# A change to a kernel

A Trainium2 kernel in raw Bass for eight cores. Each change is traced through the code before it is run; then its result is given, and at the end why.

## The inputs

From the reference program:

~~~python
kernel_name = 'mk_prb_d1_jaxref_1024_c130fe'
def setup_inputs(seed: int = 0):
    np.random.seed(seed)
    _w = jnp.asarray
    def _L0_attn_setup():
        import jax, jax.numpy as jnp
        import numpy as np
        import math
        DIM = 1024
        THETA = 10000.0
        def rope_cos_sin(seq_len, dim, dtype=jnp.float32):
            inv = 1.0 / THETA ** (jnp.arange(0, dim, 2, dtype=jnp.float32) / dim)
            t = jnp.arange(seq_len, dtype=jnp.float32)
            ang = jnp.outer(t, inv)
            return (jnp.cos(ang).astype(dtype), jnp.sin(ang).astype(dtype))
        def apply_rotary(x, cos, sin):
            B, S, D = x.shape
            xr = x[..., 0::2]
            xi = x[..., 1::2]
            or_ = xr * cos - xi * sin
            oi_ = xr * sin + xi * cos
            return jnp.stack([or_, oi_], axis=-1).reshape(B, S, D)
        key = jax.random.key(seed)
        ks = jax.random.split(key, 5)
        B, S, D = (4, 2048, DIM)
        x = jax.random.normal(ks[0], (B, S, D), dtype=jnp.float32)
        s = 1.0 / math.sqrt(D)
        wq = jax.random.normal(ks[1], (D, D), dtype=jnp.float32) * s
        wk = jax.random.normal(ks[2], (D, D), dtype=jnp.float32) * s
        wv = jax.random.normal(ks[3], (D, D), dtype=jnp.float32) * s
        wo = jax.random.normal(ks[4], (D, D), dtype=jnp.float32) * s
        return {'x': x, 'wq': wq, 'wk': wk, 'wv': wv, 'wo': wo}
    _L0_attn_in = _L0_attn_setup()
    def _L0_ffn_setup():
        import jax, jax.numpy as jnp
        import numpy as np
        HIDDEN = 1024
        N_ROUTED = 16
        N_SHARED = 2
        TOP_K = 2
        MID_R = HIDDEN // 4
        MID_S = HIDDEN // 2
        key = jax.random.key(seed)
        ks = jax.random.split(key, 8)
        s = 0.02
        return {'x': jax.random.normal(ks[0], (2, 1024, HIDDEN), dtype=jnp.float32), 'router_w': jax.random.normal(ks[1], (HIDDEN, N_ROUTED), dtype=jnp.float32) * s, 'wg_r': jax.random.normal(ks[2], (N_ROUTED, HIDDEN, MID_R), dtype=jnp.float32) * s, 'wu_r': jax.random.normal(ks[3], (N_ROUTED, HIDDEN, MID_R), dtype=jnp.float32) * s, 'wd_r': jax.random.normal(ks[4], (N_ROUTED, MID_R, HIDDEN), dtype=jnp.float32) * s, 'wg_s': jax.random.normal(ks[5], (N_SHARED, HIDDEN, MID_S), dtype=jnp.float32) * s, 'wu_s': jax.random.normal(ks[6], (N_SHARED, HIDDEN, MID_S), dtype=jnp.float32) * s, 'wd_s': jax.random.normal(ks[7], (N_SHARED, MID_S, HIDDEN), dtype=jnp.float32) * s}
    _L0_ffn_in = _L0_ffn_setup()
    _d = {
        "L0_attn_x": _L0_attn_in["x"],
        "L0_attn_wq": _L0_attn_in["wq"],
        "L0_attn_wk": _L0_attn_in["wk"],
        "L0_attn_wv": _L0_attn_in["wv"],
        "L0_attn_wo": _L0_attn_in["wo"],
        "L0_ffn_router_w": _L0_ffn_in["router_w"],
        "L0_ffn_wg_r": _L0_ffn_in["wg_r"],
        "L0_ffn_wu_r": _L0_ffn_in["wu_r"],
        "L0_ffn_wd_r": _L0_ffn_in["wd_r"],
        "L0_ffn_wg_s": _L0_ffn_in["wg_s"],
        "L0_ffn_wu_s": _L0_ffn_in["wu_s"],
        "L0_ffn_wd_s": _L0_ffn_in["wd_s"],
    }
    _x0 = _d["L0_attn_x"]
    _d["L0_attn_x"] = jax.random.normal(jax.random.fold_in(jax.random.key(seed), 1), (8, 4096, 1024), dtype=_x0.dtype)
    del _x0
    return _d
~~~

## The kernel

This version passes the check below. Parts that the changes do not touch are left out, as marked.

~~~python
import math
from contextlib import ExitStack
import numpy as np
import ml_dtypes
import concourse.bass as bass
import concourse.mybir as mybir
from concourse.bass_utils import run_bass_kernel_spmd
F32 = mybir.dt.float32
BF16 = mybir.dt.bfloat16
I32 = mybir.dt.int32
AF = mybir.ActivationFunctionType
ALU = mybir.AluOpType
AX = mybir.AxisListType
BFNP = ml_dtypes.bfloat16
S = 4096
D = 1024
NCH = 8
NE = 16
MID_R = 256
NTT = S // 512
NTOK = S // 128
NRT = 2 * S // 128 + NE - 1
SCALE = 1.0 / 32.0
EPS_LN = 1e-5
EPS_RT = 1e-9
C_ZERO, C_NHALF, C_DESC, C_ROW, C_K, C_T, C_TOK, C_P = 0, 1, 2, 18, 34, 66, 145, 177
NCST = 178
XV, REG, KEEP, END = 16512, 90240, 223360, 229344
class Chain:
    def __init__(self, eng, sem):
        self.eng, self.sem, self.n = eng, sem, 0
    def step(self, inst):
        inst.then_inc(self.sem, 1)
        self.n += 1
    def hold(self):
        self.eng.wait_ge(self.sem, self.n)
def first_plan():
    p = [("N", 0), ("N", 1), ("T", 0), ("N", 2), ("T", 1), ("N", 3), ("T", 2), ("N", 4), ("T", 3),
# ... lines 39 to 65 left out
def build():
    nc = bass.Bass("TRN2", target_bir_lowering=False)
    root = ExitStack()
    def din(name, shape, dt):
        return nc.dram_tensor(name, shape, dt, kind="ExternalInput").ap()
    def dscr(name, shape, dt):
        return nc.dram_tensor(name, shape, dt).ap()
# ... lines 73 to 87 left out
    out_d = nc.dram_tensor("out", [S + 128, D], F32, kind="ExternalOutput").ap()
# ... lines 89 to 91 left out
    def sem(stack, name):
        return stack.enter_context(nc.semaphore(name))
    def sems(stack, name, n):
        return [sem(stack, "%s%d" % (name, i)) for i in range(n)]
    slab = root.enter_context(nc.sbuf_tensor("slab", [128, END - XV], mybir.dt.uint8))
    class Area:
        def __init__(self, at, end):
            self.at, self.end = at, end
        def take(self, name, cols, dt):
            size = -(-cols * (2 if dt == BF16 else 4) // 32) * 32
            t = nc.alloc_sbuf_tensor_at(name, [128, cols], dt, offset=self.at)
            self.at += size
            assert self.at <= self.end, (name, self.at, self.end)
            return t
    keep = Area(KEEP, END)
    sqr = keep.take("squaresS", 3 * 128, BF16)
    ident, ltri, ones = sqr[:, 0:128], sqr[:, 128:256], sqr[:, 256:384]
# ... lines 109 to 116 left out
    small = keep.take("smallS", 64, F32)
    nc.const_aps.register(F32, 0.0, cst[:, C_ZERO:C_ZERO + 1])
    xv = nc.alloc_sbuf_tensor_at("xvS", [128, 9 * 4096], BF16, offset=XV)
    pall = root.enter_context(nc.psum_tensor("pall", [128, 4096], F32))
    def bank(b):
        return pall[:, b * 512:(b + 1) * 512]
    def bank16(b):
        return bank(b).bitcast(BF16)
    def xnt(tt, c):
        o = (tt + 1) * 4096 + c * 512
        return xv[:, o:o + 512]
    def run_block(tensor, vector, scalar, sync, gpsimd):
        with nc.Block() as block:
            block.tensor(tensor)
            block.vector(vector)
            block.scalar(scalar)
            block.sync(sync)
            block.gpsimd(gpsimd)
    wa_at, wb_at, wvo_at = REG + 65536, REG + 81920, REG + 98304
    stage_at, base_at = REG + 114688, REG + 126976
    def sb_at(name, cols, dt, at):
        return nc.alloc_sbuf_tensor_at(name, [128, cols], dt, offset=at)
# ... lines 139 to 141 left out
    def phase_s():
# ... lines 143 to 156 left out
        def xb(g):
            return g if g < 8 else 8 + g % 3
        def xrb(g):
            return g if g < 8 else 8 + g % 2
# ... lines 161 to 273 left out
        def scalar(act):
            act.wait_ge(s_c, 32)
            act.activation(small[:, 60:61], cst[:, C_ZERO:C_ZERO + 1], AF.Tanh)
            for p in plan:
# ... lines 278 to 286 left out
                elif p[0] == "T":
# ... lines 288 to 291 left out
                    act.copy(xv[:, o:o + 4096].rearrange("p (c t) -> p c t", c=NCH)[
                        :, :, (g % 4) * 128:(g % 4) * 128 + 128],
                        bank16(b).rearrange("p (c t) -> p c t", c=NCH)).then_inc(s_tev, 1)
                elif p[0] == "GU":
                    q = gu_no[p[1:]]
# ... lines 297 to 301 left out
                elif p[0] == "DN":
                    for h in range(2):
                        d = 8 * p[1] + 2 * p[2] + h
                        act.wait_ge(s_dn, d + 1)
                        if d >= 3:
                            act.wait_ge(s_st[d % 3], 16 * (d // 3))
                        act.copy(dst[d % 3][:, :], bank(6 + h)).then_inc(s_dne, 1)
                elif p[0] == "RT" and p[1] == 3:
                    act.wait_ge(s_lm, 1)
                    act.activation(t1[:, :], t1[:, :], AF.Exp)
                    act.activation(v32[3][:, :], v32[3][:, :], AF.Exp).then_inc(s_ex, 1)
        def vector(dve):
            own = Chain(dve, s_own)
            def do(inst):
                own.step(inst)
                own.hold()
            def over_t(v):
                return v.rearrange("p (t o) -> p t o", o=1).to_broadcast([128, NTOK, NE])
            def over_e(v):
                return v.rearrange("p (o e) -> p o e", o=1).to_broadcast([128, NTOK, NE])
            def te(a):
                return a[:, :].rearrange("p (t e) -> p t e", e=NE)
            desc = cst[:, C_DESC:C_DESC + NE]
            tok1 = cst[:, C_TOK:C_TOK + NTOK]
            def best(src, one, m):
                do(dve.reduce_max(m, te(src), AX.X))
                do(dve.tensor_tensor(te(t1), te(src), over_t(m), ALU.is_ge))
                do(dve.tensor_tensor(te(t1), te(t1), over_e(desc), ALU.mult))
                do(dve.reduce_max(v32[2][:, :], te(t1), AX.X))
                do(dve.tensor_tensor(te(one), te(t1), over_t(v32[2][:, :]), ALU.is_equal))
            def route(k):
                own.hold()
                if k == 0:
                    dve.wait_ge(s_norm, NTOK)
                    dve.wait_ge(s_tp, NTOK)
                    dve.wait_ge(s_xst[8], 16 * 12)
                    dve.wait_ge(s_xst[9], 16 * 12)
# ... lines 339 to 402 left out
                else:
                    tb = tabl[:, :].rearrange("p (t c) -> p t c", c=2)
                    do(dve.memset(tabl[:, :], 0))
                    dve.tensor_copy(tb[:, :, 0], cst[:, C_ROW:C_ROW + 1].to_broadcast([128, NRT])
                                    ).then_inc(s_pads, 1)
            sb_et = rs.take("s_et", NRT, F32)
            same = rs.take("s_same", NRT, F32)
            for p in plan:
                if p[0] == "N":
                    g = p[1]
                    s, xx = stat[g % 3], xs[xb(g)]
                    dve.wait_ge(s_x[xb(g)], 16 * (1 if g < 8 else (g - 8) // 3 + 1))
                    if g >= 3:
                        dve.wait_ge(s_norm, g - 2)
                    own.hold()
                    own.step(dve.bn_stats(s[:, 0:6], xx[:, 0:512]))
                    own.step(dve.bn_stats(s[:, 6:12], xx[:, 512:1024]))
                    own.hold()
                    own.step(dve.bn_aggr(s[:, 12:14], s[:, 0:12].rearrange("p (a b) -> p a b", a=2)))
                    own.hold()
                    own.step(dve.tensor_scalar(s[:, 14:15], s[:, 13:14], EPS_LN, None, ALU.add))
                    dve.tensor_scalar(s[:, 15:16], s[:, 12:13], -1.0, None, ALU.mult).then_inc(s_stat, 1)
                elif p[0] == "R":
                    g, n = p[1], b1_no[p]
                    dve.wait_ge(s_b1, n + 1)
                    dve.tensor_copy(lg[:, g * NE:g * NE + NE], bank(1)[:, 0:NE]).then_inc(s_b1e, 1)
                elif p[0] == "F":
                    k, n = p[1], b1_no[p]
                    dve.wait_ge(s_b1, n + 1)
                    dve.tensor_copy(wvo[:, (k // 2) * D + (k % 2) * 512:(k // 2) * D + (k % 2) * 512 + 512],
                                    bank(1)).then_inc(s_b1e, 1)
                elif p[0] == "GU":
                    tt, m = p[1:]
                    q = gu_no[p[1:]]
                    b = 2 + 2 * (q % 2)
                    dve.wait_ge(s_th, q + 1)
                    own.step(dve.scalar_tensor_tensor(th[q % 2][:, :], th[q % 2][:, :], 1.0, bank(b),
                                                      ALU.add, ALU.mult))
                    if tt >= 2 and m == 0:
                        dve.wait_ge(s_dn, 8 * (tt - 1))
                    dve.wait_ge(s_u, q + 1)
                    own.hold()
                    dve.scalar_tensor_tensor(hs[tt % 2][:, m * 512:m * 512 + 512], th[q % 2][:, :], 0.5,
                                             bank(b + 1), ALU.mult, ALU.mult).then_inc(s_h, 1)
                elif p[0] == "RT":
                    if p[1] == 0:
                        dve.wait_ge(s_b1e, NB1)
                    route(p[1])
        def gpsimd(gp):
            pn = 0
            def shared(m):
                gp.dma_start(wg[:, m * 1024:(m + 1) * 1024], wgs_d[m]).then_inc(s_w[m], 16)
                gp.dma_start(wu[:, m * 1024:(m + 1) * 1024], wus_d[m]).then_inc(s_w[m], 16)
            shared(0)
            gp.dma_start(rw[:, :], rw_d).then_inc(s_c2, 16)
            for p in plan:
                if p[0] == "N":
# ... lines 460 to 467 left out
                    gp.wait_ge(s_pown, pn)
                    gp.tensor_tensor(s[:, 17:18], s[:, 15:16], s[:, 16:17], ALU.mult).then_inc(s_pow, 1)
                    if g in (1, 3, 5):
                        shared((g + 1) // 2)
                elif p[0] == "GU":
                    tt, m = p[1:]
                    q = gu_no[p[1:]]
                    if tt == 0 and m + 4 < NCH:
                        if q:
                            gp.wait_ge(s_g, q)
                        shared(m + 4)
                    elif tt == 1 and m < 4:
                        gp.wait_ge(s_g, q)
                        for k in range(2 * m, 2 * m + 2):
                            gp.dma_start(wd[:, k * 1024:(k + 1) * 1024], wds_d[k]).then_inc(s_wd, 16)
                    elif tt in (2, 3):
                        gp.wait_ge(s_g, q)
                        if q == gu_no[2, 0]:
                            gp.wait_ge(s_tp, 8)
                            for i in range(8):
                                gp.wait_ge(s_xst[i], 16)
                        to, of, done = (wv, wv_d, s_wv) if tt == 2 else (wo, wo_d, s_wo)
                        gp.dma_start(to[:, m * D:(m + 1) * D], of[:, m * D:(m + 1) * D]).then_inc(done, 16)
                    elif tt in (6, 7):
                        gp.wait_ge(s_g, q)
                        if q == gu_no[6, 0]:
                            gp.wait_ge(s_b1, b1_no["F", 15] + 1)
                        to, of = (wk, wk_d) if tt == 6 else (wq, wq_d)
                        gp.dma_start(to[:, m * D:(m + 1) * D], of[:, m * D:(m + 1) * D]).then_inc(s_kq, 16)
            gp.dma_start(xn_d[S:S + 128, :], zero_d).then_inc(s_zero, 16)
# ... lines 498 to 503 left out
        def sync(sp):
            def load(g):
                sp.dma_start(xs[xb(g)][:, :], x_d[g * 128:g * 128 + 128, :]).then_inc(s_x[xb(g)], 16)
# ... lines 507 to 511 left out
            for p in plan:
                if p[0] == "N":
                    g = p[1]
                    sp.wait_ge(s_norm, g + 1)
                    if 8 <= g + 3 < NTOK:
                        load(g + 3)
                    sp.dma_start(xn_d[g * 128:g * 128 + 128, :], xr[xrb(g)][:, :]
                                 ).then_inc(s_xst[xrb(g)], 16)
                elif p[0] == "DN":
                    tt, j = p[1:]
                    for h in range(2):
# ... lines 523 to 534 left out
        st.close()
    kall = sb_at("kallS", NTT * 4096, BF16, REG)
    q_first = sb_at("q_first", NCH * 128, BF16, lg_at)
    s_q = sems(root, "ql", 2)
    def phase_pa():
        tab = [sb_at("p_tab%d" % i, 1536, F32, stage_at + 6144 * i) for i in range(2)]
        rot = sb_at("p_rot", 1024, F32, base_at)
        qst = sb_at("p_qst", 1024, BF16, base_at + 4096)
        s_tab, s_qst = sems(root, "p_tab", 2), sem(root, "p_qst")
        s_pair, s_rope, s_v, s_ve = sem(root, "p_pair"), sem(root, "p_rope"), sem(root, "p_v"), sem(root, "p_ve")
        s_own, s_slot, s_back = sem(root, "p_own"), sem(root, "p_slot"), sem(root, "p_back")
        NI = NTT * 4
        pairs = ((0, 1), (2, 3), (6, 7))
        def values(pe, i):
            tt, c = i // 4, i % 4
            for h in range(2):
                v = 2 * i + h
                if v >= 2:
                    pe.wait_ge(s_ve, v - 1)
                for d in range(NCH):
                    mm = pe.matmul(bank(4 + h), xnt(tt, d)[:, c * 128:c * 128 + 128],
                                   wvo[:, d * D + h * 512:d * D + h * 512 + 512],
                                   start=(d == 0), stop=(d == NCH - 1))
                mm.then_inc(s_v, 1)
        def tensor_p(pe):
            for i in range(NI):
                tt, c = i // 4, i % 4
                for kind, w in enumerate((wk, wq)):
# ... lines 563 to 571 left out
                if i >= 1:
                    values(pe, i - 1)
            values(pe, NI - 1)
        def scalar_p(act):
            for i in range(NI):
                for h in range(2):
                    act.wait_ge(s_v, 2 * i + h + 1)
                    act.copy(xv[:, i * 1024 + h * 512:i * 1024 + h * 512 + 512], bank(4 + h)
                             ).then_inc(s_ve, 1)
        def vector_p(dve):
            own = Chain(dve, s_own)
            for i in range(NI):
                tt, c = i // 4, i % 4
                tb = tab[i % 2]
                dve.wait_ge(s_tab[i % 2], 16 * (i // 2 + 1))
                for kind in range(2):
                    u = 2 * i + kind
                    b = pairs[u % 3][0] * 512
                    if kind == 0:
                        o = tt * 4096 + c * 512
                        re, im = kall[:, o:o + 512], kall[:, o + 2048:o + 2560]
                    else:
                        re, im = qst[:, 0:512], qst[:, 512:1024]
                        if i >= 1:
                            dve.wait_ge(s_qst, 32 * i)
                    dve.wait_ge(s_pair, u + 1)
                    if u >= 1:
                        dve.wait_ge(s_rope, u)
                    own.step(dve.tensor_mul(rot[:, :], pall[:, b:b + 1024], tb[:, 0:1024]))
                    own.hold()
                    own.step(dve.tensor_sub(re, rot[:, 0:512], rot[:, 512:1024]))
                    own.hold()
                    own.step(dve.tensor_mul(rot[:, :], pall[:, b:b + 1024], tb[:, 512:1536]))
                    own.hold()
                    dve.tensor_add(im, rot[:, 0:512], rot[:, 512:1024]).then_inc(s_rope, 1)
        def gpsimd_p(gp):
            for n in range(64):
                gp.wait_ge(s_pair, 3 * n // 4 + 1)
                gp.indirect_dma_start(slot_d, bass.IndirectOffsetOnAxis(ap=sidx[:, n:n + 1], axis=0),
                                      rec[:, 2 * n:2 * n + 2], None).then_inc(s_slot, 16)
            gp.wait_ge(s_slot, 16 * 64)
            gp.dma_start(tabl[:, :], slot_d.rearrange("(p t) c -> p (t c)", t=NRT)).then_inc(s_back, 16)
            gp.wait_ge(s_back, 16)
        def sync_p(sp):
            def table(i):
                sp.dma_start(tab[i % 2][:, :], tab_d[i]).then_inc(s_tab[i % 2], 16)
            table(0)
            table(1)
            for i in range(NI):
                tt, c = i // 4, i % 4
                sp.wait_ge(s_rope, 2 * i + 2)
                if i + 2 < NI:
                    table(i + 2)
                for half in range(2):
                    col = (c + 4 * half) * 128
                    sp.dma_start(q_d[4 * tt:4 * tt + 4, :, col:col + 128].rearrange("t p q -> p t q"),
                                 qst[:, half * 512:half * 512 + 512].rearrange("p (t q) -> p t q", t=4)
                                 ).then_inc(s_qst, 16)
                if i == 3:
                    sp.wait_ge(s_qst, 32 * 4)
                    sp.dma_start(q_first[:, :], q_d[0]).then_inc(s_q[0], 16)
        ar = Area(REG + 65536, KEEP)
        sc = ar.take("a_sc", S, F32)
        pr = ar.take("a_pr", S, BF16)
        qb = [q_first, ar.take("a_q1", NCH * 128, BF16)]
        ob = ar.take("a_o", D, F32)
        wgu = [ar.take("a_wgu%d" % i, 2 * NCH * MID_R, BF16) for i in range(2)]
        wdb = [ar.take("a_wd%d" % i, 2 * D, BF16) for i in range(2)]
        xg = [ar.take("a_xg%d" % i, D, BF16) for i in range(2)]
        xgt = ar.take("a_xgt", D, BF16)
        ta = ar.take("a_t", MID_R, F32)
        hh = ar.take("a_h", MID_R, BF16)
        ht = ar.take("a_ht", MID_R, BF16)
        ys = Area(XV + 8 * 8192, REG)
        yb = [ys.take("a_y%d" % i, D, F32) for i in range(2)]
        pt = [ar.take("a_pt%d" % i, 512, BF16) for i in range(3)]
        mx = small[:, 0:8]
        nmx = [small[:, 8 + i:9 + i] for i in range(2)]
        lp = [small[:, 12 + 4 * i:16 + 4 * i] for i in range(2)]
        rl = [small[:, 20 + i:21 + i] for i in range(2)]
        s_x, s_acc = sem(root, "a_xl"), sem(root, "a_acc")
        s_xg, s_wg, s_wd = sems(root, "a_xgl", 2), sems(root, "a_wgl", 2), sems(root, "a_wdl", 2)
        s_qk, s_se, s_mx, s_exp = sem(root, "a_qk"), sem(root, "a_se"), sem(root, "a_mx"), sem(root, "a_exp")
        s_t, s_te, s_av, s_oe, s_rl = sem(root, "a_t_"), sem(root, "a_te"), sem(root, "a_av"), sem(root, "a_oe"), sem(root, "a_rl")
        s_r1, s_r1e, s_r2, s_th, s_h = sem(root, "a_r1"), sem(root, "a_r1e"), sem(root, "a_r2"), sem(root, "a_th"), sem(root, "a_h_")
        s_r3, s_r3e, s_y, s_ye = sem(root, "a_r3"), sem(root, "a_r3e"), sem(root, "a_y_"), sem(root, "a_ye")
        s_own2 = sem(root, "a_own")
        B0 = 6
        NSTEP = 8 * NTOK + 9
        def stage(n):
            return ((n - B0) // 3, (n - B0) % 3) if n >= B0 else (-1, 0)
        def tensor_a(pe):
            def weigh(k):
                if k == 0:
                    pe.wait_ge(s_ve, 2 * NI)
                pe.wait_ge(s_te, k + 1)
                if k % 8 == 0 and k >= 8:
                    pe.wait_ge(s_oe, k // 8)
                for kc in range(4):
                    for h in range(2):
                        o = (4 * (k % 8) + kc) * 1024 + h * 512
                        mm = pe.matmul(bank(4 + h), pt[k % 3][:, kc * 128:kc * 128 + 128],
                                       xv[:, o:o + 512],
                                       start=(k % 8 == 0 and kc == 0), stop=(k % 8 == 7 and kc == 3))
                mm.then_inc(s_av, 1)
            def turn(k):
                pe.wait_ge(s_exp, 4 * (k // 8) + (k % 8) // 2 + 1)
                if k >= 2:
                    pe.wait_ge(s_te, k - 1)
                for kc in range(4):
                    o = (k % 8) * 512 + kc * 128
                    mm = pe.matmul(bank16(2 + k % 2)[:, kc * 128:kc * 128 + 128], pr[:, o:o + 128],
                                   ident, start=True, stop=True, is_transpose=True)
                mm.then_inc(s_t, 1)
            for n in range(NSTEP):
                i, s = n // 8, n % 8
                if i < NTOK:
                    if s == 0:
                        pe.wait_ge(s_q[i % 2], 16 * (i // 2 + 1))
                    if n == 0:
                        pe.wait_ge(s_rope, 2 * NI)
                    if n >= 2:
                        pe.wait_ge(s_se, n - 1)
                    for c in range(NCH):
                        o = s * 4096 + c * 512
                        mm = pe.matmul(bank(n % 2), qb[i % 2][:, c * 128:c * 128 + 128],
                                       kall[:, o:o + 512], start=(c == 0), stop=(c == NCH - 1))
                    mm.then_inc(s_qk, 1)
                if n >= 9 and n < 8 * NTOK:
                    weigh(n - 9)
                if 8 <= n < 8 * NTOK + 8:
                    turn(n - 8)
                if n >= 8 * NTOK:
                    weigh(n - 9)
                t, what = stage(n)
                if what == 0 and 0 <= t <= NRT:
                    if t >= 1:
                        pe.wait_ge(s_r3e, t)
                        pe.wait_ge(s_wd[(t - 1) % 2], 16 * ((t - 1) // 2 + 1))
                        for m in range(2):
                            mm = pe.matmul(bank(7), ht[:, m * 128:m * 128 + 128],
                                           wdb[(t - 1) % 2][:, m * D:m * D + 512],
                                           start=(m == 0), stop=(m == 1))
                        mm.then_inc(s_y, 1)
                    if t < NRT:
                        pe.wait_ge(s_xg[t % 2], 16 * (t // 2 + 1))
                        for c in range(NCH):
                            mm = pe.matmul(bank16(6)[:, c * 128:c * 128 + 128],
                                           xg[t % 2][:, c * 128:c * 128 + 128], ident,
                                           start=True, stop=True, is_transpose=True)
                        mm.then_inc(s_r1, 1)
                elif what == 1 and 0 <= t <= NRT:
                    if t < NRT:
                        pe.wait_ge(s_wg[t % 2], 16 * (t // 2 + 1))
                        pe.wait_ge(s_r1e, t + 1)
                        if t >= 1:
                            pe.wait_ge(s_ye, 2 * t - 1)
                        for c in range(NCH):
                            mm = pe.matmul(bank(7), xgt[:, c * 128:c * 128 + 128],
                                           wgu[t % 2][:, c * 512:(c + 1) * 512],
                                           start=(c == 0), stop=(c == NCH - 1))
                        mm.then_inc(s_r2, 1)
                    if t >= 1:
                        if t < NRT:
                            pe.wait_ge(s_r1e, t + 1)
                        for m in range(2):
                            mm = pe.matmul(bank(6), ht[:, m * 128:m * 128 + 128],
                                           wdb[(t - 1) % 2][:, m * D + 512:m * D + 1024],
                                           start=(m == 0), stop=(m == 1))
                        mm.then_inc(s_y, 1)
                elif what == 2 and 0 <= t < NRT:
                    pe.wait_ge(s_h, t + 1)
                    if t >= 1:
                        pe.wait_ge(s_ye, 2 * t)
                    for m in range(2):
                        mm = pe.matmul(bank16(6)[:, m * 128:m * 128 + 128], hh[:, m * 128:m * 128 + 128],
                                       ident, start=True, stop=True, is_transpose=True)
                    mm.then_inc(s_r3, 1)
        def scalar_a(act):
            def expo(i, k):
                if k == 0:
                    act.wait_ge(s_mx, i + 1)
                    if i >= 2:
                        act.wait_ge(s_rl, i - 1)
                if i >= 1:
                    act.wait_ge(s_t, 8 * (i - 1) + 2 * k + 2)
                act.activation(pr[:, k * 1024:(k + 1) * 1024], sc[:, k * 1024:(k + 1) * 1024], AF.Exp,
                               bias=nmx[i % 2], accum_out=lp[i % 2][:, k:k + 1]).then_inc(s_exp, 1)
            for n in range(NSTEP):
                i, s = n // 8, n % 8
                t, what = stage(n)
                if s == 0 and 1 <= i <= NTOK:
                    expo(i - 1, 2)
                if s == 1 and 1 <= i <= NTOK:
                    expo(i - 1, 3)
                if what == 0 and 0 <= t <= NRT:
                    if t >= 1:
                        act.wait_ge(s_y, 2 * t - 1)
                        if t >= 3:
                            act.wait_ge(s_acc, 16 * y_done(t - 3))
                        act.copy(yb[(t - 1) % 2][:, 0:512], bank(7)).then_inc(s_ye, 1)
                    if t < NRT:
                        act.wait_ge(s_r1, t + 1)
                        if t >= 1:
                            act.wait_ge(s_r2, t)
                        act.copy(xgt[:, :], bank16(6)).then_inc(s_r1e, 1)
                elif what == 1 and 0 <= t <= NRT:
                    if t < NRT:
                        act.wait_ge(s_r2, t + 1)
                        if t >= 1:
                            act.wait_ge(s_h, t)
                        act.activation(ta[:, :], bank(7)[:, 0:MID_R], AF.Tanh, scale=0.5).then_inc(s_th, 1)
                    if t >= 1:
                        act.wait_ge(s_y, 2 * t)
                        act.copy(yb[(t - 1) % 2][:, 512:1024], bank(6)).then_inc(s_ye, 1)
                if s == 7 and i < NTOK:
                    expo(i, 0)
                    expo(i, 1)
        def vector_a(dve):
            own = Chain(dve, s_own2)
            w_of = tabl[:, :].rearrange("p (t c) -> p t c", c=2)
            for n in range(NSTEP):
                i, s = n // 8, n % 8
                t, what = stage(n)
                if i < NTOK:
                    dve.wait_ge(s_qk, n + 1)
                    if i >= 1:
                        dve.wait_ge(s_exp, 4 * (i - 1) + s // 2 + 1)
                    dve.tensor_scalar(sc[:, s * 512:(s + 1) * 512], bank(n % 2), SCALE, None,
                                      ALU.mult, ALU.max, accum_out=mx[:, s:s + 1]).then_inc(s_se, 1)
                    if s == 7:
                        dve.wait_ge(s_se, n + 1)
                        if i >= 2:
                            dve.wait_ge(s_exp, 4 * (i - 1))
                        dve.reduce_max(nmx[i % 2], mx, AX.X, negate=True).then_inc(s_mx, 1)
                if s == 4 and 1 <= i <= NTOK:
                    dve.wait_ge(s_exp, 4 * i)
                    if i >= 3:
                        dve.wait_ge(s_oe, i - 2)
                    own.step(dve.reduce_sum(rl[(i - 1) % 2], lp[(i - 1) % 2], AX.X))
                    own.hold()
                    dve.reciprocal(rl[(i - 1) % 2], rl[(i - 1) % 2]).then_inc(s_rl, 1)
                if s == 0 and i >= 2:
                    a = i - 2
                    dve.wait_ge(s_av, 8 * a + 8)
                    dve.wait_ge(s_x, 16 * (a + 1))
                    dve.wait_ge(s_rl, a + 1)
                    dve.scalar_tensor_tensor(ob[:, :], pall[:, 4 * 512:6 * 512], rl[a % 2], ob[:, :],
                                             ALU.mult, ALU.add).then_inc(s_oe, 1)
                k = n - 8
                if 0 <= k < 8 * NTOK:
                    dve.wait_ge(s_t, k + 1)
                    if k >= 3:
                        dve.wait_ge(s_av, k - 2)
                    if k == 2:
                        dve.wait_ge(s_qst, 32 * NI)
                    dve.tensor_copy(pt[k % 3][:, :], bank16(2 + k % 2)[:, 0:512]).then_inc(s_te, 1)
                if what == 1 and 0 <= t < NRT:
                    dve.wait_ge(s_th, t + 1)
                    own.step(dve.scalar_tensor_tensor(ta[:, :], ta[:, :], 1.0, bank(7)[:, 0:MID_R],
                                                      ALU.add, ALU.mult))
                    if t >= 1:
                        dve.wait_ge(s_r3, t)
                    own.hold()
                    dve.scalar_tensor_tensor(hh[:, :], ta[:, :], w_of[:, t, 1:2].bitcast(F32),
                                             bank(7)[:, MID_R:2 * MID_R], ALU.mult, ALU.mult
                                             ).then_inc(s_h, 1)
                elif what == 2 and 0 <= t < NRT:
                    dve.wait_ge(s_r3, t + 1)
                    if t >= 1:
                        dve.wait_ge(s_y, 2 * t)
                    dve.tensor_copy(ht[:, :], bank16(6)[:, 0:MID_R]).then_inc(s_r3e, 1)
        added = []
        for n in range(NSTEP):
            t, what = stage(n)
            if n % 8 == 0 and n >= 16:
                added.append(("O", n // 8 - 2))
            if what == 1 and 1 <= t <= NRT:
                added.append(("Y", t - 1))
        def y_done(t):
            return added.index(("Y", t)) + 1
        def o_done(i):
            return added.index(("O", i)) + 1
        def gpsimd_a(gp):
            row_of = tabl[:, :].rearrange("p (t c) -> p t c", c=2)
            def rows(t):
                gp.indirect_dma_start(xg[t % 2][:, :], None, xn_d,
                                      bass.IndirectOffsetOnAxis(ap=row_of[:, t, 0:1], axis=0)
                                      ).then_inc(s_xg[t % 2], 16)
            def gate_up(t):
                gp.indirect_dma_start(wgu[t % 2][:, :], None, wgu_d,
                                      bass.IndirectOffsetOnAxis(ap=widx[:, t:t + 1], axis=0),
                                      bounds_check=last_row, oob_is_err=False).then_inc(s_wg[t % 2], 16)
            def down(t):
                gp.indirect_dma_start(wdb[t % 2][:, :], None, wdr_d,
                                      bass.IndirectOffsetOnAxis(ap=widx[:, t:t + 1], axis=0),
                                      bounds_check=last_row, oob_is_err=False).then_inc(s_wd[t % 2], 16)
            last_row = gp.to_reg(NE * 128 - 1)
            gp.wait_ge(s_v, 2 * NI)
            gp.wait_ge(s_rope, 2 * NI)
            rows(0)
            gate_up(0)
# ... lines 874 to 876 left out
            for n in range(NSTEP):
                t, what = stage(n)
                if n % 8 == 0 and n >= 16:
                    i = n // 8 - 2
                    gp.wait_ge(s_oe, i + 1)
                    if o_done(i) > 1:
                        gp.wait_ge(s_acc, 16 * (o_done(i) - 1))
                    gp.dma_start(out_d[i * 128:i * 128 + 128, :], ob[:, :], accum_op=ALU.add
                                 ).then_inc(s_acc, 16)
                if what == 0 and 0 <= t and t + 2 < NRT:
                    gp.wait_ge(s_r1, t + 1)
                    rows(t + 2)
                if what == 1 and 0 <= t <= NRT:
                    if t + 2 < NRT:
                        gp.wait_ge(s_r2, t + 1)
                        gate_up(t + 2)
                    if t >= 1:
# ... lines 894 to 896 left out
                        gp.indirect_dma_start(
                            out_d, bass.IndirectOffsetOnAxis(ap=row_of[:, t - 1, 0:1], axis=0),
                            yb[(t - 1) % 2][:, :], None, compute_op=ALU.add).then_inc(s_acc, 16)
                    if t + 1 < NRT:
                        if t >= 1:
# ... lines 902 to 904 left out
        def sync_a(sp):
            sp.wait_ge(s_pair, 2 * NI)
            sp.wait_ge(s_qst, 32 * NI)
            sp.dma_start(qb[1][:, :], q_d[1]).then_inc(s_q[1], 16)
            sp.dma_start(ob[:, :], x_d[0:128, :]).then_inc(s_x, 16)
            for i in range(NTOK):
                if i + 2 < NTOK:
                    sp.wait_ge(s_qk, 8 * (i + 1))
                    sp.dma_start(qb[i % 2][:, :], q_d[i + 2]).then_inc(s_q[i % 2], 16)
                if i >= 1:
                    sp.wait_ge(s_acc, 16 * o_done(i - 1))
                    sp.dma_start(ob[:, :], x_d[i * 128:i * 128 + 128, :]).then_inc(s_x, 16)
        def tensor(pe):
            tensor_p(pe)
            tensor_a(pe)
        def vector(dve):
            vector_p(dve)
            vector_a(dve)
        def scalar(act):
            scalar_p(act)
            scalar_a(act)
        def sync(sp):
            sync_p(sp)
            sync_a(sp)
        def gpsimd(gp):
            gpsimd_p(gp)
            gpsimd_a(gp)
        run_block(tensor, vector, scalar, sync, gpsimd)
    phase_s()
    phase_pa()
    root.close()
    return nc
def chunk_major(w):
    C = w.shape[0] // 128
    return np.ascontiguousarray(
        w.reshape(C, 128, w.shape[1]).transpose(1, 0, 2).reshape(128, -1))
# ... lines 941 to 946 left out
    def pieces(w):
        a = w.reshape(2, NCH, 128, 4, 128).transpose(0, 3, 2, 1, 4)
        return np.ascontiguousarray(a.reshape(NCH, 128, NCH * 128))
# ... lines 950 to 962 left out
def host_constants():
    squares = np.concatenate([np.eye(128), np.triu(np.ones((128, 128)), 1), np.ones((128, 128))], axis=1)
    inv = 1.0 / (10000.0 ** (np.arange(0, D, 2, dtype=np.float32) / D))
    ang = np.outer(np.arange(S, dtype=np.float32), inv)
# ... lines 967 to 974 left out
    cst[:, C_T:C_T + NRT] = np.arange(NRT)
    cst[:, C_TOK:C_TOK + NTOK] = np.arange(NTOK) * 128 + np.arange(128)[:, None] + 1
    cst[:, C_P] = np.arange(128)
    return {"cst": cst, "zeros": np.zeros((128, D), np.float32), "squares": squares.astype(BFNP), "tab": np.ascontiguousarray(tab)}
_NC_CACHE = {}
def get_nc():
    if "nc" not in _NC_CACHE:
        _NC_CACHE["nc"] = build()
    return _NC_CACHE["nc"]
# ... lines 984 to 1002 left out
~~~

## The check

Each version is built for the chip and then run in the instruction-level simulator with its race detector on. The run must end, and the outputs must be finite and agree with the reference within bounds. A version can fail by a data race, a semaphore race, a deadlock, NaN or inf, wrong values, a read of memory that it has not written, or a refusal by the build. The simulator fills memory that was never written with NaN and refuses most reads of bytes that still belong to an earlier tile.

## Change 1, to the kernel above

~~~diff
--- before.py
+++ after.py
@@ -644,15 +644,20 @@
         ht = ar.take("a_ht", MID_R, BF16)
         ys = Area(XV + 8 * 8192, REG)
         yb = [ys.take("a_y%d" % i, D, F32) for i in range(2)]
-        pt = [ar.take("a_pt%d" % i, 512, BF16) for i in range(3)]
-        mx = small[:, 0:8]
-        nmx = [small[:, 8 + i:9 + i] for i in range(2)]
-        lp = [small[:, 12 + 4 * i:16 + 4 * i] for i in range(2)]
-        rl = [small[:, 20 + i:21 + i] for i in range(2)]
+        run = ar.take("a_run", 512, F32)
+        top = ar.take("a_top", 128, F32)
+        la = [ar.take("a_l%d" % i, 128, F32) for i in range(2)]
+        ident32 = ar.take("a_ident", 128, F32)
+        one32 = small[:, 0:1]
+        mx = [small[:, 2 + i:3 + i] for i in range(2)]
+        rl = [small[:, 4 + i:5 + i] for i in range(2)]
+        turned, peak, total = bank(3)[:, 0:128], bank(3)[:, 128:256], bank(3)[:, 256:257]
         s_x, s_acc = sem(root, "a_xl"), sem(root, "a_acc")
         s_xg, s_wg, s_wd = sems(root, "a_xgl", 2), sems(root, "a_wgl", 2), sems(root, "a_wdl", 2)
-        s_qk, s_se, s_mx, s_exp = sem(root, "a_qk"), sem(root, "a_se"), sem(root, "a_mx"), sem(root, "a_exp")
-        s_t, s_te, s_av, s_oe, s_rl = sem(root, "a_t_"), sem(root, "a_te"), sem(root, "a_av"), sem(root, "a_oe"), sem(root, "a_rl")
+        s_qk, s_se, s_run, s_exp = sem(root, "a_qk"), sem(root, "a_se"), sem(root, "a_run"), sem(root, "a_exp")
+        s_top, s_tt, s_mx, s_pk, s_sub = sem(root, "a_top"), sem(root, "a_tt"), sem(root, "a_mx"), sem(root, "a_pk"), sem(root, "a_sub")
+        s_av, s_oe, s_la, s_l, s_rl = sem(root, "a_av"), sem(root, "a_oe"), sem(root, "a_la"), sem(root, "a_l"), sem(root, "a_rl")
+        s_id = sem(root, "a_id")
         s_r1, s_r1e, s_r2, s_th, s_h = sem(root, "a_r1"), sem(root, "a_r1e"), sem(root, "a_r2"), sem(root, "a_th"), sem(root, "a_h_")
         s_r3, s_r3e, s_y, s_ye = sem(root, "a_r3"), sem(root, "a_r3e"), sem(root, "a_y_"), sem(root, "a_ye")
         s_own2 = sem(root, "a_own")
@@ -664,25 +669,22 @@
             def weigh(k):
                 if k == 0:
                     pe.wait_ge(s_ve, 2 * NI)
-                pe.wait_ge(s_te, k + 1)
+                pe.wait_ge(s_exp, 4 * (k // 8) + (k % 8) // 2 + 1)
                 if k % 8 == 0 and k >= 8:
                     pe.wait_ge(s_oe, k // 8)
                 for kc in range(4):
                     for h in range(2):
                         o = (4 * (k % 8) + kc) * 1024 + h * 512
-                        mm = pe.matmul(bank(4 + h), pt[k % 3][:, kc * 128:kc * 128 + 128],
+                        mm = pe.matmul(bank(4 + h), pr[:, (k % 8) * 512 + kc * 128:(k % 8) * 512 + kc * 128 + 128],
                                        xv[:, o:o + 512],
                                        start=(k % 8 == 0 and kc == 0), stop=(k % 8 == 7 and kc == 3))
                 mm.then_inc(s_av, 1)
-            def turn(k):
-                pe.wait_ge(s_exp, 4 * (k // 8) + (k % 8) // 2 + 1)
-                if k >= 2:
-                    pe.wait_ge(s_te, k - 1)
-                for kc in range(4):
-                    o = (k % 8) * 512 + kc * 128
-                    mm = pe.matmul(bank16(2 + k % 2)[:, kc * 128:kc * 128 + 128], pr[:, o:o + 128],
-                                   ident, start=True, stop=True, is_transpose=True)
-                mm.then_inc(s_t, 1)
+            def spread(i):
+                pe.wait_ge(s_mx, i + 1)
+                if i >= 1:
+                    pe.wait_ge(s_sub, 4 * i)
+                pe.matmul(peak, mx[i % 2].to_broadcast([128, 128]), ident32[:, :],
+                          start=True, stop=True).then_inc(s_pk, 1)
             for n in range(NSTEP):
                 i, s = n // 8, n % 8
                 if i < NTOK:
@@ -690,19 +692,26 @@
                         pe.wait_ge(s_q[i % 2], 16 * (i // 2 + 1))
                     if n == 0:
                         pe.wait_ge(s_rope, 2 * NI)
-                    if n >= 2:
-                        pe.wait_ge(s_se, n - 1)
-                    for c in range(NCH):
-                        o = s * 4096 + c * 512
-                        mm = pe.matmul(bank(n % 2), qb[i % 2][:, c * 128:c * 128 + 128],
-                                       kall[:, o:o + 512], start=(c == 0), stop=(c == NCH - 1))
+                    if n >= 3:
+                        pe.wait_ge(s_se, n - 2)
+                    for kc in range(4):
+                        for c in range(NCH):
+                            o = s * 4096 + c * 512 + kc * 128
+                            mm = pe.matmul(bank(n % 3)[:, kc * 128:kc * 128 + 128], kall[:, o:o + 128],
+                                           qb[i % 2][:, c * 128:c * 128 + 128],
+                                           start=(c == 0), stop=(c == NCH - 1))
                     mm.then_inc(s_qk, 1)
-                if n >= 9 and n < 8 * NTOK:
+                if s == 0 and 1 <= i <= NTOK:
+                    spread(i - 1)
+                if n >= 9:
                     weigh(n - 9)
-                if 8 <= n < 8 * NTOK + 8:
-                    turn(n - 8)
-                if n >= 8 * NTOK:
-                    weigh(n - 9)
+                if s == 7 and 1 <= i <= NTOK:
+                    pe.wait_ge(s_la, 2 * i)
+                    if i >= 2:
+                        pe.wait_ge(s_rl, i - 1)
+                    for h in range(2):
+                        mm = pe.matmul(total, la[h][:, :], one32, start=(h == 0), stop=(h == 1))
+                    mm.then_inc(s_l, 1)
                 t, what = stage(n)
                 if what == 0 and 0 <= t <= NRT:
                     if t >= 1:
@@ -747,18 +756,33 @@
                         mm = pe.matmul(bank16(6)[:, m * 128:m * 128 + 128], hh[:, m * 128:m * 128 + 128],
                                        ident, start=True, stop=True, is_transpose=True)
                     mm.then_inc(s_r3, 1)
+                if s == 7 and i < NTOK:
+                    pe.wait_ge(s_top, i + 1)
+                    if i >= 1:
+                        pe.wait_ge(s_mx, i)
+                    else:
+                        pe.wait_ge(s_id, 2)
+                    pe.matmul(turned, top[:, :], ident32[:, :], start=True, stop=True, is_transpose=True
+                              ).then_inc(s_tt, 1)
         def scalar_a(act):
             def expo(i, k):
-                if k == 0:
-                    act.wait_ge(s_mx, i + 1)
-                    if i >= 2:
-                        act.wait_ge(s_rl, i - 1)
+                act.wait_ge(s_sub, 4 * i + k + 1)
                 if i >= 1:
-                    act.wait_ge(s_t, 8 * (i - 1) + 2 * k + 2)
+                    act.wait_ge(s_av, 8 * (i - 1) + 2 * k + 2)
+                    act.wait_ge(s_la, 2 * (i - 1) + k // 2 + 1)
                 act.activation(pr[:, k * 1024:(k + 1) * 1024], sc[:, k * 1024:(k + 1) * 1024], AF.Exp,
-                               bias=nmx[i % 2], accum_out=lp[i % 2][:, k:k + 1]).then_inc(s_exp, 1)
+                               scale=SCALE).then_inc(s_exp, 1)
             for n in range(NSTEP):
                 i, s = n // 8, n % 8
+                if s == 0 and 1 <= i <= NTOK:
+                    expo(i - 1, 0)
+                if i < NTOK:
+                    act.wait_ge(s_qk, n + 1)
+                    if i >= 1:
+                        act.wait_ge(s_exp, 4 * (i - 1) + s // 2 + 1)
+                    act.copy(sc[:, s * 512:(s + 1) * 512], bank(n % 3)).then_inc(s_se, 1)
+                if s in (1, 3, 5) and 1 <= i <= NTOK:
+                    expo(i - 1, (s + 1) // 2)
                 t, what = stage(n)
                 if s == 0 and 1 <= i <= NTOK:
                     expo(i - 1, 2)
@@ -784,48 +808,64 @@
                     if t >= 1:
                         act.wait_ge(s_y, 2 * t)
                         act.copy(yb[(t - 1) % 2][:, 512:1024], bank(6)).then_inc(s_ye, 1)
-                if s == 7 and i < NTOK:
-                    expo(i, 0)
-                    expo(i, 1)
         def vector_a(dve):
             own = Chain(dve, s_own2)
             w_of = tabl[:, :].rearrange("p (t c) -> p t c", c=2)
+            def less(i, k):
+                part = sc[:, k * 1024:(k + 1) * 1024].rearrange("p (k q) -> p k q", q=128)
+                if k == 0:
+                    dve.wait_ge(s_pk, i + 1)
+                dve.wait_ge(s_se, 8 * i + 8)
+                dve.tensor_sub(part, part, peak.rearrange("p (o q) -> p o q", o=1).to_broadcast([128, 8, 128])
+                               ).then_inc(s_sub, 1)
+            def add_up(i, h):
+                dve.wait_ge(s_exp, 4 * i + 2 * h + 2)
+                if i >= 1:
+                    dve.wait_ge(s_l, i)
+                dve.reduce_sum(la[h][:, :], pr[:, h * 2048:(h + 1) * 2048].rearrange("p (k q) -> p q k", q=128),
+                               AX.X).then_inc(s_la, 1)
+            dve.wait_ge(s_qst, 32 * NI)
+            dve.tensor_copy(ident32[:, :], ident).then_inc(s_id, 1)
+            dve.tensor_copy(one32, ones[:, 0:1]).then_inc(s_id, 1)
             for n in range(NSTEP):
                 i, s = n // 8, n % 8
                 t, what = stage(n)
+                if s == 0 and 1 <= i <= NTOK:
+                    less(i - 1, 0)
                 if i < NTOK:
-                    dve.wait_ge(s_qk, n + 1)
-                    if i >= 1:
-                        dve.wait_ge(s_exp, 4 * (i - 1) + s // 2 + 1)
-                    dve.tensor_scalar(sc[:, s * 512:(s + 1) * 512], bank(n % 2), SCALE, None,
-                                      ALU.mult, ALU.max, accum_out=mx[:, s:s + 1]).then_inc(s_se, 1)
+                    dve.wait_ge(s_se, n + 1)
+                    if s == 1:
+                        if i >= 1:
+                            dve.wait_ge(s_top, i)
+                        dve.tensor_max(run[:, :], sc[:, 0:512], sc[:, 512:1024]).then_inc(s_run, 1)
+                    elif s >= 2:
+                        dve.wait_ge(s_run, 7 * i + s - 1)
+                        dve.tensor_max(run[:, :], run[:, :], sc[:, s * 512:(s + 1) * 512]).then_inc(s_run, 1)
                     if s == 7:
-                        dve.wait_ge(s_se, n + 1)
+                        dve.wait_ge(s_run, 7 * i + 7)
+                        if i >= 1:
+                            dve.wait_ge(s_tt, i)
+                        dve.reduce_max(top[:, :], run[:, :].rearrange("p (k q) -> p q k", q=128), AX.X
+                                       ).then_inc(s_top, 1)
+                        dve.wait_ge(s_tt, i + 1)
                         if i >= 2:
-                            dve.wait_ge(s_exp, 4 * (i - 1))
-                        dve.reduce_max(nmx[i % 2], mx, AX.X, negate=True).then_inc(s_mx, 1)
-                if s == 4 and 1 <= i <= NTOK:
-                    dve.wait_ge(s_exp, 4 * i)
-                    if i >= 3:
-                        dve.wait_ge(s_oe, i - 2)
-                    own.step(dve.reduce_sum(rl[(i - 1) % 2], lp[(i - 1) % 2], AX.X))
-                    own.hold()
-                    dve.reciprocal(rl[(i - 1) % 2], rl[(i - 1) % 2]).then_inc(s_rl, 1)
+                            dve.wait_ge(s_pk, i - 1)
+                        dve.reduce_max(mx[i % 2], turned, AX.X).then_inc(s_mx, 1)
+                if s in (1, 3, 5) and 1 <= i <= NTOK:
+                    less(i - 1, (s + 1) // 2)
+                if s in (2, 6) and 1 <= i <= NTOK:
+                    add_up(i - 1, s // 4)
                 if s == 0 and i >= 2:
                     a = i - 2
+                    dve.wait_ge(s_l, a + 1)
+                    if a >= 2:
+                        dve.wait_ge(s_oe, a - 1)
+                    dve.reciprocal(rl[a % 2], total).then_inc(s_rl, 1)
                     dve.wait_ge(s_av, 8 * a + 8)
                     dve.wait_ge(s_x, 16 * (a + 1))
                     dve.wait_ge(s_rl, a + 1)
                     dve.scalar_tensor_tensor(ob[:, :], pall[:, 4 * 512:6 * 512], rl[a % 2], ob[:, :],
                                              ALU.mult, ALU.add).then_inc(s_oe, 1)
-                k = n - 8
-                if 0 <= k < 8 * NTOK:
-                    dve.wait_ge(s_t, k + 1)
-                    if k >= 3:
-                        dve.wait_ge(s_av, k - 2)
-                    if k == 2:
-                        dve.wait_ge(s_qst, 32 * NI)
-                    dve.tensor_copy(pt[k % 3][:, :], bank16(2 + k % 2)[:, 0:512]).then_inc(s_te, 1)
                 if what == 1 and 0 <= t < NRT:
                     dve.wait_ge(s_th, t + 1)
                     own.step(dve.scalar_tensor_tensor(ta[:, :], ta[:, :], 1.0, bank(7)[:, 0:MID_R],
~~~

### Trace

1. The diff, hunk by hunk.
 - Buffers: `pt` (3 x 512 BF16), `lp` and `nmx` go. `run`, `top`, `la[2]` and `ident32` are added from `ar`; `one32`, `mx[2]` and `rl[2]` are placed in `small`; `turned`, `peak` and `total` lie in bank 3.
 - Semaphores: `s_t` and `s_te` go. `s_run`, `s_top`, `s_tt`, `s_pk`, `s_sub`, `s_la`, `s_l` and `s_id` come.
 - `tensor_a`: `weigh` reads `pr` directly, `turn` goes, and `spread` is new. Scores are written transposed in banks `n % 3`. The `total` matmul comes at s == 7, and `turned` at the end of an s == 7 trip.
 - `scalar_a`: `expo` gets new waits. `expo(i - 1, 0)`, a score copy into `sc`, and `expo(i - 1, (s + 1) // 2)` at s in (1, 3, 5) are inserted before `t, what = stage(n)`. The calls `expo(i, 0)` and `expo(i, 1)` at s == 7 are removed.
 - `vector_a`: `less`, `add_up`, the running maximum and the new reciprocal are added. The `pt` copies are removed.

2. Space. `ar` spans REG+65536 = 155776 to KEEP = 223360, which is 67584 bytes. The takes are sc 16384, pr 8192, q1 2048, ob 4096, wgu 16384, wdb 8192, xg 4096, xgt 2048, ta 1024, hh 512 and ht 512, summing to 63488. The new ones are run 2048, top 512, la 1024 and ident32 512, which make 4096. The total is 67584, exactly the limit, and `self.at <= self.end` holds.

3. Aliasing of the new tail. `run` begins at 155776 + 63488 = 219264, inside `rot` (217216 to 221312). `top`, `la` and `ident32` cover 221312 to 223360, which is `qst`. Could the `ident32` write meet a DMA still reading `qst`? `dve.wait_ge(s_qst, 32 * NI)` stands directly before it and requires every such DMA to have landed. `rot` is used only by Vector's rotary steps. The first `run` write follows `s_se`, hence `s_qk`, hence the PE's wait on `s_rope` of 2 * NI. Both are ordered.

4. Operands. `top`, `ident32`, `mx`, `la` and `one32` are all F32, so no matmul mixes widths. `peak` has `mx` broadcast along the free dimension as the stationary operand, giving out[m, q] = mx[q], which is the wanted layout. Bank 3 is written by the PE and read by Vector, never by GpSimd. `ident32` and `one32` are written by Vector with `s_id` reaching 2, and the PE waits for 2 before its first `turned`. `less` reads one PSUM input beside one SBUF input, within the limit of one PSUM tensor input on the Vector engine that the Trainium skill's PSUM page gives. Nothing here stops the build.

5. First row block, n = 0 to 7. ACT copies scores n = 0..7, and `s_se` goes to 8. The PE waits for `s_se` n - 2, so n = 3 waits for 1: bank 0 is free again by then.
 Vector at s = 1 takes the first maximum; s = 2 waits for `s_run` 1 and s = 7 for 6; then `wait_ge(s_run, 7)` precedes `top`. Counts agree.
 At n = 7 the PE issues scores, the routed gate/up matmul, then waits for `s_top` 1 and issues `turned`. Vector waits for `s_tt` 1, reduces into `mx[0]`, and goes on to `s_th` 1. ACT at n = 7 has copied and can issue the tanh. The trip completes with `s_mx` = 1.

6. Which `expo` calls does ACT now issue? After the inserted code the hunk's own context keeps `t, what = stage(n)`, `if s == 0 and 1 <= i <= NTOK:` and `expo(i - 1, 2)` without a minus sign. The following `if s == 1 and 1 <= i <= NTOK:` with `expo(i - 1, 3)` lies between hunks and is also untouched. For one row block the ACT order is therefore: s = 0 calls k = 0, copies, then calls k = 2; s = 1 copies, calls k = 1, then k = 3; s = 3 calls k = 2 again; s = 5 calls k = 3 again. That is six exponentials where the counts `4 * i + ...` assume four.

7. Trip n = 8 (i = 1, s = 0), with values.
 PE: scores for n = 8 need `s_se` 6, satisfied. `spread(0)` needs `s_mx` 1, satisfied, and `s_pk` becomes 1.
 Vector: `less(0, 0)` needs `s_pk` 1 and `s_se` 8, and `s_sub` becomes 1. It then waits for `s_se` 9.
 ACT: `expo(0, 0)` needs `s_sub` 1, and `s_exp` becomes 1. The copy needs `s_qk` 9 and `s_exp` 4 * 0 + 0 + 1 = 1, and `s_se` becomes 9. Next comes the retained `expo(0, 2)`, whose first line is `act.wait_ge(s_sub, 4 * i + k + 1)`, a wait for 3.

8. Can `s_sub` reach 3 while ACT stands there? It is incremented only in `less`. After `less(0, 0)`, the next calls are `less(0, 1)` at n = 9 and `less(0, 2)` at n = 11, from `(s + 1) // 2`. In trip n = 9 Vector first meets `dve.wait_ge(s_se, n + 1)`, a wait for 10, which stands before `less(i - 1, (s + 1) // 2)`. The tenth `s_se` comes from ACT's copy in trip n = 9, behind the stalled `expo(0, 2)` in ACT's program. ACT waits for Vector's n = 11 and Vector waits for ACT's n = 9: a cycle.

9. Might Vector be stopped earlier, or let through some other way? At n = 8, stage gives t = 0, what = 2, so Vector waits for `s_r3` 1, which the PE issues after `s_h` 1 from Vector's n = 7. This clears. The only other incrementer candidate for `s_se` would be another engine, and the only printed `then_inc(s_se, 1)` in this phase is ACT's copy. The partly unprinted `gpsimd_a` feeds the routed tiles; it has no printed increment on either of these semaphores and cannot run ACT's or Vector's program.

10. Could a race show before the stall? ACT's n = 8 copy rewrites sc[0:512], read by the running maximum and by `expo(0, 0)`; `s_sub` and `s_exp` order both. Bank 3: `turned` is read before `s_mx`, and `peak` is written after it. Banks 0 to 2 are guarded by `s_se`. `pr` is first written at `expo(0, 0)`, over the old wq area, long after the projection matmuls behind `s_qk`. Nothing unordered appears by n = 8.

11. Remaining places. Had ACT not stalled, the doubled increments would put `s_exp` out of step with `weigh` and `add_up`, but that code is never reached. The `total` matmul at s == 7 and the reciprocal reading it also lie beyond the stall.

12. Weighing. The stall is certain on every schedule, in the ninth step of the attention loop, from two exact counts: `s_sub` at 1 against a wait for 3, and `s_se` at 9 against a wait for 10. Space, aliasing and operand rules close. The forecast is a hang with ACT and Vector waiting on each other.

Verdict before the run: it deadlocks (chance of passing: 3 in 100).

### Result

The version deadlocked.

~~~text
DeadlockException: Deadlock detected!
simulate(): machine quiescent with 5 timeline(s) still parked — deadlock:
  Core 0: ACT waits for DVE, DVE waits for ACT.
  Core 0: ACT is stuck at I-22879 (EventSemaphore, just before kernel.py:773): a_sub (Sem188) is 1 and must be >= 3. DVE I-20541 (TensorTensor, kernel.py:819) would add 1, but comes 4 instructions after I-20537, where DVE is stuck; 126 more instructions would add to it.
  Core 0: DVE is stuck at I-20537 (EventSemaphore, just before kernel.py:840): a_se (Sem181) is 9 and must be >= 10. ACT I-22883 (TensorCopy, kernel.py:783) would add 1, but comes 4 instructions after I-22879, where ACT is stuck; 246 more instructions would add to it.
  Core 0: SP is stuck at I-25373 (EventSemaphore, just before kernel.py:953): a_qk (Sem180) is 11 and must be >= 16. PE I-6749 (Matmult, kernel.py:700) would add 1, but comes 45 instructions after I-6704, where PE is stuck; 244 more instructions would add to it.
  Core 0: PL is stuck at I-25710 (EventSemaphore, just before kernel.py:902): a_r2 (Sem197) is 1 and must be >= 2. PE I-6713 (Matmult, kernel.py:739) would add 1, but comes 9 instructions after I-6704, where PE is stuck; 77 more instructions would add to it.
  Core 0: PE is stuck at I-6704 (EventSemaphore, just before kernel.py:739): a_r1e (Sem196) is 1 and must be >= 2. ACT I-22892 (TensorCopy, kernel.py:801) would add 1, but comes 13 instructions after I-22879, where ACT is stuck; 77 more instructions would add to it.
~~~

## Trying a fix

Steps 6 to 8 found it: ACT's `a_sub` 1 against 3 is the retained `expo(i - 1, 2)`, and DVE's `a_se` 9 against 10 is the next copy. PE, SP and PL follow. Both retained calls, k = 2 and k = 3, must go; the inserted schedule already issues them.

~~~diff
--- before.py
+++ after.py
@@ -785,8 +785,4 @@
                     expo(i - 1, (s + 1) // 2)
                 t, what = stage(n)
-                if s == 0 and 1 <= i <= NTOK:
-                    expo(i - 1, 2)
-                if s == 1 and 1 <= i <= NTOK:
-                    expo(i - 1, 3)
                 if what == 0 and 0 <= t <= NRT:
                     if t >= 1:
~~~

Each row block then has four exponentials, at s = 0, 1, 3 and 5, each after its `less`, so `s_exp` advances by four and matches `weigh`, `add_up` and the copies. The new risk is code past the ninth step that never ran: bank 3 holds `total` across the `start=True` writes of `turned` and `spread`. Those clear bits and leave data, and the waits for `s_rl`, `s_la` and `s_av` recount correctly. A pass is likely. Chance of passing: 88 in 100.

The patched version passed the check.

The run confirms that the two calls were the fault and that the order behind them passes the check; the patched version was not run on a chip. The patch cures the fault and gives up nothing of the change. The forecast's "code past the ninth step that never ran" is too wide: in the failing run PE had issued `weigh(0)` and `weigh(1)` and stood in trip n = 10.

## Why change 1 failed

The deciding rule comes from the code: each engine runs its own program in order, so a count due later in a stalled program never arrives. A chip would hang too, since the code's waits themselves form the cycle. In the kernel before the change the same calls waited for `s_t` alone, and only from the second row block on, not for a Vector count due in a later trip.

The trace in hindsight. Step 6 decided it by noticing that the two old calls survive as unchanged lines; steps 7 and 8 gave the exact cycle. One clause is false: step 11 says that the code of `weigh` and `add_up` is never reached. Of `s_exp`, `weigh(0)` and `weigh(1)` ask only for 1, which `expo(0, 0)` gave, and the PE passed both before it stopped, as `a_qk` at 11 and its wait for `a_r1e` 2 show; only `add_up` is not reached. In step 10, "over the old wq area" rests on left-out lines: `pr` starts at the address `wb_at`, and which weight lies there is not printed. Step 11's count mismatch concerns the same two calls and goes with them in the patched version. The build's acceptance settles the space and operand doubts of steps 2 and 4 for the checker. The patched version's pass settles the later order for the checker only.

To carry over. When a change moves calls to other trips of a loop and gives them new waits, list every call that remains on that engine, unchanged lines included, and check that each awaited count is due before the other engine waits for a count that this engine gives only after that call.
